# A change to a kernel

A Trainium2 kernel in raw Bass. Each change is traced through the code before it is run; then its result is given, and at the end why.

## The inputs

From the reference program:

~~~python
kernel_name = 'mk_cond_seq_d2_seqx_r2_78c132'
~~~

The reference program's inputs, by name, type and shape:

~~~text
x: float32 [4, 1024, 512]
cond_1024: float32 [4, 512]
L0_cond_ada_w: float32 [512, 3072]
L0_cond_ada_b: float32 [3072]
L0_cond_ssm_w1: float32 [512, 512]
L0_cond_ssm_b1: float32 [512]
L0_cond_ssm_w2: float32 [512, 512]
L0_cond_ssm_b2: float32 [512]
L0_cond_ff_w1: float32 [512, 1024]
L0_cond_ff_b1: float32 [1024]
L0_cond_ff_w2: float32 [1024, 512]
L0_cond_ff_b2: float32 [512]
L1_cond_ln_g: float32 [512]
L1_cond_ln_b: float32 [512]
L1_cond_Wg: float32 [512, 512]
L1_cond_bg: float32 [512]
L1_cond_Wb: float32 [512, 512]
L1_cond_bb: float32 [512]
L1_cond_Wqkv: float32 [1536, 512]
L1_cond_bqkv: float32 [1536]
L1_cond_Wp: float32 [512, 512]
L1_cond_bp: float32 [512]
L1_cond_W1: float32 [2048, 512]
L1_cond_b1: float32 [2048]
L1_cond_W2: float32 [512, 2048]
L1_cond_b2: float32 [512]
~~~

## The kernel

This version passes the check below. Parts that the changes do not touch are left out, as marked.

~~~python
from contextlib import ExitStack
import concourse.bass as bass
from concourse import mybir
P = 128
B, N, D = 4, 1024, 512
T = B * N
FF = 2 * D
H, HD = 16, 32
KT = D // P
FT = FF // P
CH = 512
NCH = T // CH
TT = CH // P
G = B * KT
# ... lines 15 to 20 stand in the diff
ALU = mybir.AluOpType
ACT = mybir.ActivationFunctionType
AX = mybir.AxisListType
SHIFT_MSA, SCALE_MSA, GATE_MSA, SHIFT_MLP, SCALE_MLP, GATE_MLP, GAMMA, BETA, SLN_S, SLN_T = range(10)
TURNED = (SCALE_MSA, SHIFT_MSA, SCALE_MLP, SHIFT_MLP, SLN_S, SLN_T)
SPREAD = (GATE_MSA, GATE_MLP, SLN_S, SLN_T)
# ... lines 27 to 29 left out
HI, LO = 0, 1
TERMS = ((HI, HI), (HI, LO), (LO, HI))
# ... lines 32 to 34 left out
def add_bias(pe, sh, out, row):
    at = BIAS_AT[row // 2]
    pe.matmul(out, sh.ones2[at:at + 2, :], sh.bias_rows[at:at + 2, row % 2, :], start=True, stop=False)
def split_product(pe, out, stationary, moving, start, stop):
    for n, (a, b) in enumerate(TERMS):
        last = pe.matmul(out, stationary(a), moving(b), start=start and n == 0, stop=stop and n == len(TERMS) - 1)
    return last
def wait_apart(eng, passed, waits):
# ... lines 43 to 48 stand in the diff
    with ExitStack() as ctx:
        def sb(name, shape, dt=F32):
            return ctx.enter_context(nc.sbuf_tensor(name, shape, dt))
        def sem(name):
            return ctx.enter_context(nc.semaphore(name))
        RING = 4
        mod_w = sb("mod_w", [P, RING, KT, D])
        cond = sb("cond", [P, KT, B])
        silu = sb("silu", [P, KT, B])
        rows = sb("rows", [B, 10, D])
        lngb4 = sb("lngb4", [B, 2, D])
        br_raw = sb("br_raw", [BIAS_AT[1] + 2, 2, D])
# ... lines 61 to 63 left out
        mv = sb("su_mv", [P, TT, 2])
        ve = sb("su_ve", [P, TT])
        rstd = sb("su_rstd", [P, TT])
        cond_loaded = sem("su_cond_loaded")
        consts_loaded = sem("su_consts_loaded")
        x_loaded = sem("su_x_loaded")
# ... lines 70 to 72 left out
        mod_w_loaded = [sem(f"su_mod_w_loaded{i}") for i in range(RING)]
# ... lines 74 to 89 left out
        def _(sp):
            for n in range(8):
                if n >= RING:
                    sp.wait_ge(row_ps_ready, n - RING + 1)
                src = ada_w[:, n * D:(n + 1) * D] if n < 6 else (wg_t if n == 6 else wb_t)
# ... lines 95 to 98 left out
        def _(act):
# ... lines 100 to 116 left out
        def _(pe):
            pe.wait_ge(silu_ready, 1)
            for n in range(8):
                pe.wait_ge(mod_w_loaded[n % RING], 16 * (n // RING + 1))
# ... lines 121 to 133 left out
        def _(dve):
# ... lines 135 to 137 left out
            for n, at in enumerate(BIAS_AT):
                pair = slice(at, at + 2)
                nc.vector.tensor_copy(br_hi[pair], br_raw[pair]).then_inc(br_step, 1)
                dve.wait_ge(br_step, n + 1)
                nc.vector.scalar_tensor_tensor(sh.bias_rows[pair], br_hi[pair].bitcast(F32), mask2[pair, 0:1], br_raw[pair], ALU.mult, ALU.add)
            dve.wait_ge(x_loaded, 16)
            for t in range(TT):
                nc.vector.bn_stats(stats[:, t, :], sh.xa[:, t, :]).then_inc(stats_ready, 1)
            for t in range(TT):
                dve.wait_ge(stats_ready, t + 1)
# ... lines 148 to 154 stand in the diff
                    w = (n - 3) // 2
                    dve.wait_ge(w_hi, w + 1)
                    split_in_place(nc.vector, sh, w).then_inc(w_lo, 1)
                dve.wait_ge(row_ps_ready, n + 1)
# ... lines 159 to 161 left out
            nc.vector.tensor_tensor(rows[:, SLN_S, :], rows[:, GAMMA, :], lngb4[:, 0, :], ALU.mult).then_inc(gb_step, 1)
            nc.vector.tensor_tensor(rows[:, SLN_T, :], rows[:, GAMMA, :], lngb4[:, 1, :], ALU.mult).then_inc(gb_step, 1)
# ... lines 164 to 168 left out
        def _(pool):
# ... lines 170 to 174 left out
            nc.gpsimd.tensor_tensor(ve[:], mv[:, :, 1], sh.eps[:, 0], ALU.add).then_inc(ve_ready, 1)
            pool.wait_ge(ve_ready, 2)
            nc.gpsimd.tensor_tensor(rstd[:], ve[:], sh.minus_half[:], ALU.pow).then_inc(rstd_ready, 1)
            pool.wait_ge(gb_step, 3)
            for i, row in enumerate(SPREAD):
                pool.dma_start(sh.rows_d[i], rows[:, row, :]).then_inc(rows_stored, 16)
# ... lines 181 to 184 left out
def l0_stage(nc, sh, x_in, wqkv):
    with ExitStack() as ctx:
        def sb(name, shape, dt=F32):
            return ctx.enter_context(nc.sbuf_tensor(name, shape, dt))
        def sem(name):
# ... lines 190 to 197 stand in the diff
        gate = sb("l0_gate", [P, 2, D])
        stats = sb("l0_stats", [P, 2, TT, 6])
        mv = sb("l0_mv", [P, 2, TT, 2])
        ve = sb("l0_ve", [P, 2, TT])
        rstd = sb("l0_rstd", [P, 2, TT])
        x_loaded = sem("l0_x_loaded")
        gate_loaded = [sem("l0_gate_msa_loaded"), sem("l0_gate_mlp_loaded")]
        xn_ready = [sem("l0_xn1_ready"), sem("l0_xn2_ready")]
        turned = [sem("l0_t1_done"), sem("l0_t2_done")]
# ... lines 207 to 210 left out
        l1_done = sem("l0_l1_done")
# ... lines 212 to 220 left out
        qkv_loaded = [sem(f"l0_qkv{c}_loaded") for c in range(3)]
# ... lines 222 to 242 left out
        block = ctx.enter_context(nc.Block())
        @block.sync
        def _(sp):
            def load_x(s):
                sp.dma_start(x[:], x_v[s]).then_inc(x_loaded, 16)
# ... lines 248 to 255 stand in the diff
                    if parity == 1:
                        load_gate(0, b_next)
                if not first:
                    store(s - 1, 1 - parity)
                    if parity == 0 and not last:
                        load_gate(1, b_next)
            def store(s, slot):
                sp.wait_ge(x2_ready, TT * (s + 1))
                sp.dma_start(x2_v[s], x1[:, slot]).then_inc(x1_free, 16)
            def load_qkv(c):
                dst = sh.w0_raw[:, LO, c, :].rearrange("p (k n) -> p k n", k=KT)
                sp.dma_start(dst, wqkv[c].rearrange("(k p) n -> p k n", p=P)).then_inc(qkv_loaded[c], 16)
# ... lines 268 to 285 left out
        def _(pe):
# ... lines 287 to 363 left out
        def _(act):
# ... lines 365 to 401 left out
        def _(dve):
            def hi_parts(u0, n, dst):
                for i in range(n):
                    dve.wait_ge(gt_full, u0 + i + 1)
                    nc.vector.tensor_copy(dst[:, HI, i, :], gt[:, i % 2, :]).then_inc(gt_hi, 1)
            def ln_stats(which, s, src):
                s = s - (1 - which)
                for t in range(TT):
                    nc.vector.bn_stats(stats[:, which, t, :], src[:, t, :]).then_inc(stats_ready[which], 1)
                for t in range(TT):
                    wait_apart(dve, sh.dve_passed, [(stats_ready[which], TT * s + t + 1)])
                    nc.vector.bn_aggr(mv[:, which, t, :], stats[:, which, t, :]).then_inc(mv_ready[which], 1)
            def ln_apply(which, s, src):
                dve.wait_ge(rstd_ready[which], s + which)
                for t in range(TT):
                    if which == 1 and not (isinstance(s, int) and s == 0):
                        dve.wait_ge(turned[which], TT * (s - 1) + t + 1)
                    nc.vector.tensor_scalar(xn[which][:, t, :], src[:, t, :], mv[:, which, t, 0:1], rstd[:, which, t:t + 1],
                                            ALU.subtract, ALU.mult).then_inc(xn_ready[which], 1)
            def residual(which, s, half, src, dst, done, ready):
                for t in range(TT):
                    dve.wait_ge(done, TT * s + t + 1)
                    nc.vector.tensor_tensor(half[t][:], half[t][:], gate[:, which, :], ALU.mult).then_inc(gated[which], 1)
                    dve.wait_ge(gated[which], TT * s + t + 1)
                    nc.vector.tensor_tensor(dst[:, t, :], half[t][:], src[:, t, :], ALU.add).then_inc(ready, 1)
# ... lines 427 to 429 left out
            def step(s, parity, b, b_prev, first, last):
                lo, hi = banks(parity, 0), banks(parity, 1)
                hi_parts(uses(s, U_L1), KT, ht)
                if first:
                    for n in range(2, 4):
# ... lines 435 to 451 stand in the diff
                if not last:
                    hi_parts(uses(s, U_T1), KT, nt)
                hi_parts(uses(s, U_F1 - (KT if last else 0)), FT, hf)
            nc.vector.memset(ve[:], 0.0).then_inc(x1_free, 32)
            hi_parts(uses(None, U_T1), KT, nt)
# ... lines 457 to 466 left out
        def _(pool):
# ... lines 468 to 472 left out
            def inv_std(which, s):
                s = s - (1 - which)
                pool.wait_ge(mv_ready[which], TT * (s + 1))
                nc.gpsimd.tensor_tensor(ve[:, which, :], mv[:, which, :, 1], sh.eps[:, 0], ALU.add).then_inc(ve_ready[which], 1)
                pool.wait_ge(ve_ready[which], s + 1)
                nc.gpsimd.tensor_tensor(rstd[:, which, :], ve[:, which, :], sh.minus_half[:], ALU.pow).then_inc(rstd_ready[which], 1)
# ... lines 479 to 497 left out
def qkv_stage(nc, sh):
    with ExitStack() as ctx:
        def sb(name, shape, dt=F32):
            return ctx.enter_context(nc.sbuf_tensor(name, shape, dt))
        def sem(name):
            return ctx.enter_context(nc.semaphore(name))
        NM = 2 * KT
        w = sh.w0[:, :, 0:3].rearrange("p a c (k n) -> p a c k n", k=KT)
        x = [sh.xa, sb("qk_x", [P, TT, D])]
        xn = sb("qk_xn", [P, TT, D])
        nt = sb("qk_nt", [P, 2, 2, KT, CH], F32R)
# ... lines 509 to 512 left out
        mv = sb("qk_mv", [P, TT, 2])
        ve = sb("qk_ve", [P, TT])
        rstd = sb("qk_rstd", [P, TT])
        x_loaded = [sem("qk_x_loaded0"), sem("qk_x_loaded1")]
# ... lines 517 to 519 left out
        turned = sem("qk_turned")
# ... lines 521 to 523 left out
        qk_free = sem("qk_qk_free")
# ... lines 525 to 530 left out
        def _(sp):
            def load_x(s, slot):
                sp.dma_start(x[slot][:], x_v[s]).then_inc(x_loaded[slot], 16)
            def step(b, half):
                s = 2 * b + half
                for m in range(NM):
                    sp.wait_ge(qk_lo, NM * s + m + 1)
                    dst = sh.qk_d[m // KT, :, KT * b + m % KT, :, half * CH:(half + 1) * CH]
                    sp.dma_start(dst.rearrange("h p n -> p h n"), qk[:, m].bitcast(F32)).then_inc(qk_free, 16)
            load_x(1, 1)
            with sp.Fori(0, B - 1) as b:
                for half in range(2):
# ... lines 543 to 551 stand in the diff
                if lo is not None:
                    pe.wait_ge(qk_lo, lo)
                for t in range(TT):
                    pe.wait_ge(xn_ready, TT * s + t + 1)
                    for k in range(KT):
                        last = pe.transpose(ps[k][:, t * P:(t + 1) * P], xn[:, t, k * P:(k + 1) * P], sh.ident[:])
                    last.then_inc(turned, 1)
            def step(s, parity, last):
                pe.wait_ge(gt_hi, KT * (s + 1))
                pe.wait_ge(gt_lo, KT * (s + 1))
                for m in range(NM):
# ... lines 563 to 570 left out
                for t in range(TT):
                    pe.wait_ge(qk_lo, NM * s + KT + t + 1)
# ... lines 573 to 585 left out
        def _(act):
# ... lines 587 to 620 left out
        def _(dve):
# ... lines 622 to 658 left out
        def _(pool):
            def inv_std(s):
                pool.wait_ge(mv_ready, TT * (s + 1))
                nc.gpsimd.tensor_tensor(ve[:], mv[:, :, 1], sh.eps[:, 1], ALU.add).then_inc(ve_ready, 1)
                pool.wait_ge(ve_ready, s + 1)
                nc.gpsimd.tensor_tensor(rstd[:], ve[:], sh.minus_half[:], ALU.pow).then_inc(rstd_ready, 1)
            def lo_parts(s, parity):
                for k in range(KT):
                    pool.wait_ge(gt_hi, KT * s + k + 1)
                    nc.gpsimd.tensor_tensor(nt[:, parity, LO, k, :], gt[:, k % 2, :],
                                            nt[:, parity, HI, k, :].bitcast(F32), ALU.subtract).then_inc(gt_lo, 1)
# ... lines 670 to 677 left out
                lo_parts(2 * b + 1, 1)
def attention_stage(nc, sh, wp_t):
    with ExitStack() as ctx:
        def sb(name, shape, dt=F32):
# ... lines 682 to 688 stand in the diff
        LEAD = 13
        SWITCH = STEPS - LEAD
# ... lines 691 to 698 stand in the diff
        av_sb = sb("at_av_sb", [P, QH, CH])
        den_sb = sb("at_den_sb", [P, QH, CH])
        rden = sb("at_rden", [P, QH, CH])
        out = sb("at_out", [P, QH, CH])
        mrow = sb("at_mrow", [P, QH, UNITS])
# ... lines 704 to 710 stand in the diff
        e_done, max_done = sem("at_e_done"), sem("at_max_done")
        neg_ready = sem("at_neg_ready")
        negt_done, negt_taken = sem("at_negt_done"), sem("at_negt_taken")
        av_done, av_taken = sem("at_av_done"), sem("at_av_taken")
        pair_ready = sem("at_pair_ready")
        den_done, den_taken = sem("at_den_done"), sem("at_den_taken")
        rden_ready = sem("at_rden_ready")
        out_ready = sem("at_out_ready")
        wp_loaded, wp_split = sem("at_wp_loaded"), sem("at_wp_split")
        out_free = [sem("at_out_free0"), sem("at_out_free1")]
        et = sh.ps[0:2]
# ... lines 722 to 738 stand in the diff
            whose, at = (g + 1, (slot + 1) % RING) if i >= SWITCH else (g, slot)
            n = 2 * ((i - SWITCH) % STEPS)
            return [(whose, at, (n + a) // UNITS, (n + a) % UNITS, QH * UNITS * whose + n + a) for a in range(2)]
        FIRST_UNITS = 2 * LEAD
# ... lines 743 to 756 stand in the diff
                for part in range(2):
                    dst = qs[96 + part:97 + part, slot, half].bitcast(F32).rearrange("o j (c q) -> o (j c) q", q=P)
                    sp.dma_start(dst, neg_t[part * UNITS:(part + 1) * UNITS, :]).then_inc(negm_loaded, 16)
            def store(g, half):
# ... lines 761 to 769 stand in the diff
                if with_next:
# ... lines 771 to 784 stand in the diff
                g, slot, half, u, n = unit
                j, c = u // TT, u % TT
                if keys == 0 and not (isinstance(n, int) and n < 2):
                    pe.wait_ge(max_done, n - 1)
                pe.matmul(e_ps[u % 2][:, keys, :], qs[0:96, slot, half, j, c * P:(c + 1) * P],
                          ks[0:96, slot, j, keys * CH:(keys + 1) * CH], start=True, stop=True).then_inc(e_done, 1)
            def turn_neg(g, half):
                pe.wait_ge(neg_ready, 2 * halves(g, half))
                if not (isinstance(g, int) and g == 0):
                    pe.wait_ge(den_taken, halves(g, half) - 2)
                pe.transpose(den_ps[0:2 * UNITS, 0:P], neg[:].rearrange("p a n -> p (a n)"), sh.ident[:]).then_inc(negt_done, 1)
            def energies(g, slot, i, j):
                if not (isinstance(g, int) and HG * (STEPS * g + i) + j < 2):
                    pe.wait_ge(exp_done, HG * (STEPS * g + i) + j - 1)
                pe.matmul(et[j % 2][:], ks[0:98, slot, j, (i % KC) * P:(i % KC + 1) * P],
                          qs[0:98, slot, i // KC, j, :], start=True, stop=True).then_inc(et_done, 1)
            def av(g, slot, i):
                kc = i % KC
                pe.wait_ge(exp_done, HG * (STEPS * g + i + 1))
                if kc == 0 and not (isinstance(g, int) and g == 0 and i == 0):
                    pe.wait_ge(av_taken, QH * g + i // KC)
                for j in range(HG):
                    rows = slice(HD * j, HD * (j + 1))
                    last = pe.matmul(av_ps[rows, :], v[:, slot, kc, rows], probs[:, kc % 4, j, :],
                                     start=kc == 0, stop=kc == KC - 1)
                last.then_inc(av_done, 1)
            def den(g, pair, turned=None):
                pe.wait_ge(pair_ready, PAIRS * g + pair + 1)
                n = pair % (KC // 2)
                if n == 0 and not (isinstance(g, int) and g == 0 and pair == 0):
                    pe.wait_ge(den_taken, QH * g + pair // (KC // 2))
                if turned is not None:
                    pe.wait_ge(negt_taken, turned)
                for j in range(HG):
                    rows = slice(HD * j, HD * (j + 1))
                    last = pe.matmul(den_ps[rows, :], sh.ones_col[:], psum2[:, pair % 2, j, :],
                                     start=n == 0, stop=n == KC // 2 - 1)
                last.then_inc(den_done, 1)
            def group(g, slot, nth=None, first=False, load=True, with_next=True):
                nxt = (slot + 1) % RING
                prev = (slot + 2) % RING
                for i in range(STEPS):
                    if i % KC == 0:
                        pe.wait_ge(negm_loaded, 32 * halves(g, i // KC))
                    if with_next and i == SWITCH:
                        pe.wait_ge(stack_loaded[nxt], LOADS * (nth + 1))
                    products = [(unit, keys) for unit in units_of_step(g, slot, i, with_next) for keys in range(2)]
                    if i % 2 == 1:
                        products += [(unit, 0) for unit in units_of_step(g, slot, i + 1, with_next)[0:1]]
                        behind = (1, 1, 1, 2)
                    elif first and i == 0:
                        behind = (2, 0, 1, 1)
                    else:
                        products = products[1:]
                        behind = (1, 0, 1, 1)
                    for j in range(HG):
                        energies(g, slot, i, j)
                        for product in products[sum(behind[:j]):sum(behind[:j + 1])]:
                            max_unit(*product)
                        if j == 1:
                            if i >= 1:
                                av(g, slot, i - 1)
                            elif not first:
                                av(g - 1, prev, STEPS - 1)
                    if i % 2 == 0:
                        if i >= 4:
                            turned = {4: halves(g, 1), 12: halves(g + 1, 0) if with_next else None}.get(i)
                            den(g, (i - 4) // 2, turned)
                        elif not first:
                            den(g - 1, PAIRS - 2 + i // 2)
                    if i == TURN[1]:
                        turn_neg(g, 1)
# ... lines 857 to 872 stand in the diff
                act.wait_ge(negt_done, halves(g, half))
                if not (isinstance(g, int) and g == 0 and half == 0):
                    act.wait_ge(negm_loaded, 32 * (halves(g, half) - 1))
                nc.scalar.copy(neg_t[:], den_ps[0:2 * UNITS, 0:P]).then_inc(negt_taken, 1)
            def take_av(g, half):
                act.wait_ge(av_done, STEPS * g + KC * (half + 1))
                if not (isinstance(g, int) and g == 0):
                    act.wait_ge(out_ready, halves(g, half) - 2)
                nc.scalar.activation(av_sb[:, half], av_ps[:], ACT.Copy, scale=SOFTMAX_SCALE).then_inc(av_taken, 1)
            def take_den(g, half):
                act.wait_ge(den_done, KC // 2 * halves(g, half))
                if not (isinstance(g, int) and g == 0):
                    act.wait_ge(rden_ready, PIECES * (halves(g, half) - 2))
                nc.scalar.copy(den_sb[:, half], den_ps[:]).then_inc(den_taken, 1)
            def group(g, slot, nth=None, first=False, load=True, with_next=True):
                for i in range(STEPS):
                    if not (first and i < 4):
                        act.wait_ge(av_done, STEPS * g + i - 3)
                        act.wait_ge(pair_ready, PAIRS * g + (i - 4) // 2 + 1)
                    for j in range(HG):
                        act.wait_ge(et_done, HG * (STEPS * g + i) + j + 1)
                        nc.scalar.activation(probs[:, i % 4, j, :], et[j % 2][:], ACT.Exp).then_inc(exp_done, 1)
                        if j == 1 and i == KC:
                            take_av(g, 0)
                        if j == 1 and i == 0 and not first:
                            take_av(g - 1, 1)
                    if i == 2 and not first:
                        take_den(g - 1, 1)
                    if i == KC + 2:
                        take_den(g, 0)
                    if i == TURN[1]:
                        take_neg(g, 1)
                    if with_next and i == TURN[0]:
                        take_neg(g + 1, 0)
            act.dma_start(wp_raw[:], wp_t.rearrange("(k p) n -> p k n", p=P)).then_inc(wp_loaded, 16)
            act.wait_ge(wp_loaded, 16)
            nc.scalar.copy(sh.wp[:, HI], wp_raw[:]).then_inc(wp_split, 1)
# ... lines 910 to 914 left out
        def _(dve):
            def take_max(g, slot, half, u, n):
                dve.wait_ge(e_done, 2 * (n + 1))
                nc.vector.tensor_reduce(mrow[:, half, u:u + 1], e_ps[u % 2], AX.XY, ALU.max).then_inc(max_done, 1)
            def negate_max(g, half):
                dve.wait_ge(max_done, UNITS * halves(g, half))
                if not (isinstance(g, int) and g == 0 and half == 0):
                    dve.wait_ge(negt_done, halves(g, half) - 1)
                nc.vector.tensor_scalar(neg[:, HI, :].bitcast(F32R), mrow[:, half], -1.0, None, ALU.mult).then_inc(neg_ready, 1)
                dve.wait_ge(neg_ready, 2 * halves(g, half) - 1)
                nc.vector.scalar_tensor_tensor(neg[:, LO, :], mrow[:, half], -1.0, neg[:, HI, :], ALU.mult, ALU.subtract).then_inc(neg_ready, 1)
            def invert(g, half, piece):
                if piece == 0:
                    dve.wait_ge(den_taken, halves(g, half))
                    if not (isinstance(g, int) and g == 0):
                        dve.wait_ge(out_ready, halves(g, half) - 2)
                cols = slice(piece * PC, (piece + 1) * PC)
                nc.vector.reciprocal(rden[:, half, cols], den_sb[:, half, cols]).then_inc(rden_ready, 1)
            def group(g, slot, nth=None, first=False, load=True, with_next=True):
                for i in range(STEPS):
                    units = units_of_step(g, slot, i, with_next)
# ... lines 936 to 942 stand in the diff
                        take_max(*unit)
                    if i == TURN[1] - 1:
                        negate_max(g, 1)
                    if with_next and i == TURN[0] - 1:
                        negate_max(g + 1, 0)
            nc.vector.memset(ks[96:98].bitcast(F32), 1.0).then_inc(ones_ready, 1)
# ... lines 949 to 962 stand in the diff
                pool.wait_ge(av_taken, halves(g, half))
                pool.wait_ge(rden_ready, PIECES * halves(g, half))
# ... lines 965 to 971 stand in the diff
                    if not (first and pair < 2):
                        pool.wait_ge(den_done, PAIRS * g + pair - 1)
                    a = 2 * pair % 4
                    nc.gpsimd.tensor_tensor(psum2[:, pair % 2], probs[:, a], probs[:, a + 1], ALU.add).then_inc(pair_ready, 1)
# ... lines 976 to 1004 stand in the diff
        stats_ready, mv_ready = sem("o_stats_ready"), sem("o_mv_ready")
        ve_ready, rstd_ready, shift_ready = sem("o_ve_ready"), sem("o_rstd_ready"), sem("o_shift_ready")
        neg_mean_ready = sem("o_neg_mean_ready")
        z_norm, z_scaled = sem("o_z_norm"), sem("o_z_scaled")
# ... lines 1009 to 1012 left out
        x_v = sh.x2_d.rearrange("(s t p) d -> s p t d", s=NCH, p=P)
        y_v = y_out.rearrange("(s t p) d -> s p t d", s=NCH, p=P)
        def chunks(eng, chunk):
# ... lines 1016 to 1024 left out
        def _(sp):
            def load_a(b, half):
                for k in range(KT):
                    sp.dma_start(a_f[:, half, k], sh.at_d[KT * b + k, :, half * CH:(half + 1) * CH]).then_inc(a_loaded[half], 16)
            def load_x(b, half):
                sp.dma_start(x[:, half], x_v[2 * b + half]).then_inc(x_loaded[half], 16)
            def load_st(b, half):
                for i in range(2):
                    sp.dma_start(st[:, half, i], sh.rows_d[2 + i, b].partition_broadcast(P)).then_inc(st_loaded[half], 16)
            def chunk(s, b, half, first=False, last=False):
                if not last:
                    sp.wait_ge(a_lo, (KT - 1) * (s + 1))
                    sp.wait_ge(a_lo_last, s + 1)
                    load_a(b + 1, half)
                    sp.wait_ge(h1_ready, TT * (s + 1))
                    load_x(b + 1, half)
                if not (isinstance(s, int) and s == 0):
                    store(s - 1, 1 - half)
                    if not (isinstance(s, int) and s == NCH - 1):
                        load_st(b + half, 1 - half)
# ... lines 1045 to 1054 stand in the diff
                sp.wait_ge(z_free[half], 16 * (B + 1))
        @block.tensor
        def _(pe):
            def chunk(s, b, half, first=False, last=False):
                if not first:
# ... lines 1060 to 1072 left out
        def _(act):
            def hi_parts(s, b, half, first):
                act.wait_ge(a_loaded[half], 16 * KT * (b + 1))
                if not first:
                    act.wait_ge(p_done, TT * (s - 1))
                for k in range(KT):
                    nc.scalar.copy(a_s[:, half, HI, k], a_f[:, half, k]).then_inc(a_hi, 1)
# ... lines 1080 to 1091 left out
        def _(dve):
# ... lines 1093 to 1095 left out
            def finish(s, half):
                for t in range(TT):
                    dve.wait_ge(z_scaled, TT * s + t + 1)
                    dve.wait_ge(h1t_ready, TT * s + t + 1)
                    nc.vector.tensor_tensor(z[:, half, t, :], z[:, half, t, :], h1[:, half, t, :], ALU.add).then_inc(y_ready, 1)
# ... lines 1101 to 1140 left out
        def _(pool):
# ... lines 1142 to 1146 left out
            def chunk(s, b, half, first=False, last=False):
# ... lines 1148 to 1159 left out
                for t in range(TT):
                    pool.wait_ge(z_norm, TT * s + t + 1)
                    nc.gpsimd.tensor_tensor(h1[:, half, t, :], h1[:, half, t, :], st[:, half, 1, :], ALU.add).then_inc(h1t_ready, 1)
# ... lines 1163 to 1165 left out
def build(nc, x, cond_t, ada_w, wg_t, wb_t, row_bias, lngb, colpack, biasrows, neg_mask, ident, w1, w2, fw1, fw2, wqkv, wp_t, y,
          stages=5):
    with ExitStack() as ctx:
        sh = Shared()
        def sb(name, shape, dt=F32):
            return ctx.enter_context(nc.sbuf_tensor(name, shape, dt))
        sh.psum = ctx.enter_context(nc.psum_tensor("banks", [P, 8, CH], F32))
        sh.ps = [sh.psum[:, i] for i in range(8)]
        sh.ident = sb("ident_sb", [P, P])
        sh.cols = sb("cols", [P, NCOL])
        sh.mod = sb("mod", [P, len(TURNED), KT, B])
        sh.ones2 = sb("ones2", [BIAS_AT[1] + 2, P], F32R)
        sh.bias_rows = sb("bias_rows", [BIAS_AT[1] + 2, 2, D], F32R)
        sh.ff_loaded = [ctx.enter_context(nc.semaphore(f"ff{n}_loaded")) for n in range(4)]
        sh.ones_col = sb("ones_col", [P, HD])
        sh.minus_half = sb("minus_half", [P, TT])
        sh.eps = sb("eps", [P, 2, TT])
        sh.act_passed, sh.dve_passed, sh.pe_passed = (ctx.enter_context(nc.semaphore(f"{e}_passed")) for e in ("act", "dve", "pe"))
        sh.biasrows_in = biasrows
        sh.rows_d = nc.dram_tensor("rows_scratch", [len(SPREAD), B, D], F32, kind="Internal").ap()
        sh.x2_d = nc.dram_tensor("x2_scratch", [T, D], F32, kind="Internal").ap()
        sh.qk_d = nc.dram_tensor("qk_scratch", [2, 2, G, P, N], F32, kind="Internal").ap()
        sh.v_d = nc.dram_tensor("v_scratch", [G, P, KC, P], F32, kind="Internal").ap()
        sh.at_d = nc.dram_tensor("attn_scratch", [G, P, N], F32, kind="Internal").ap()
# ... lines 1190 to 1206 stand in the diff
            out_stage(nc, sh, y)
def layout(i):
    import numpy as np
    a = {k: np.asarray(v) for k, v in i.items()}
    f = "L0_cond_", "L1_cond_"
    cols = lambda v: v.reshape(-1, P).T
    by_kind = a[f[1] + "Wqkv"].reshape(D, 3, D)
    b_kind = a[f[1] + "bqkv"].reshape(D, 3)
    out = {
        "x": a["x"].reshape(T, D),
        "cond_t": a["cond_1024"].T.reshape(KT, P, B).transpose(1, 0, 2),
# ... lines 1218 to 1244 left out
~~~

## The check

Each version is built for the chip and then run in the instruction-level simulator with its race detector on. The run must end, and the outputs must be finite and agree with the reference within bounds. A version can fail by a data race, a semaphore race, a deadlock, NaN or inf, wrong values, a read of memory that it has not written, or a refusal by the build. The simulator fills memory that was never written with NaN and refuses most reads of bytes that still belong to an earlier tile. The race detector takes semaphore waits and drains, with what follows from them, as order. Queue order serves between TensorE's matmuls and transposes, except in the row-tile case below; on another engine it does not order a compute instruction's write after an earlier compute instruction's read, whatever the distance. It also counts as data races, when nothing orders them, two engines on one PSUM bank and 32-partition quadrant, reads included; two matmuls from different row tiles of one tiling mode into one bank and quadrant; and two Pool instructions in which different Q7 cores both read or both write the same 16 partitions, the cores being counted from each operand's start partition. A wait on an engine's compute instruction covers its earlier compute instructions. Most reads of SBUF or PSUM bytes last written under another tensor's name are refused, padding included.

## Change 1, to the kernel above

~~~diff
--- before.py
+++ after.py
@@ -15,6 +15,8 @@
 HG = P // HD
 KC = N // P
 QH = N // CH
+RING = 3
+STACK_LOADS = 9
 L0_EPS, L1_EPS = 1e-6, 1e-5
 F32 = mybir.dt.float32
 F32R = mybir.dt.float32r
@@ -43,6 +45,23 @@
     for semaphore, value in waits:
         eng.wait_ge(semaphore, value)
     eng.sem_inc(passed, 1)
+def early(nc, *specs):
+    with ExitStack() as ctx:
+        return [ctx.enter_context(nc.sbuf_tensor(*spec)) for spec in specs]
+def load_stack(eng, sh, qs, ks, g, slot):
+    for row, part in enumerate((HI, LO, HI)):
+        src = sh.qk_d[1, part, g].rearrange("(j d) n -> d j n", d=HD)
+        eng.dma_start(ks[HD * row:HD * (row + 1), slot].bitcast(F32), src).then_inc(sh.stack_loaded[slot], 16)
+    for half in range(QH):
+        for row, part in enumerate((HI, HI, LO)):
+            src = sh.qk_d[0, part, g, :, half * CH:(half + 1) * CH].rearrange("(j d) n -> d j n", d=HD)
+            eng.dma_start(qs[HD * row:HD * (row + 1), slot, half].bitcast(F32), src).then_inc(sh.stack_loaded[slot], 16)
+def load_projection_input(eng, sh, a_f, x, st, b, half):
+    for k in range(KT):
+        eng.dma_start(a_f[:, half, k], sh.at_d[KT * b + k, :, half * CH:(half + 1) * CH]).then_inc(sh.a_loaded[half], 16)
+    eng.dma_start(x[:, half], sh.x2_d[b * N + half * CH:b * N + (half + 1) * CH].rearrange("(t p) d -> p t d", p=P)).then_inc(sh.x_loaded[half], 16)
+    for i in range(2):
+        eng.dma_start(st[:, half, i], sh.rows_d[2 + i, b].partition_broadcast(P)).then_inc(sh.st_loaded[half], 16)
 def split_in_place(eng, sh, n):
     return eng.tensor_tensor(sh.w0[:, LO, n, :], sh.w0_raw[:, LO, n, :], sh.w0[:, HI, n, :].bitcast(F32), ALU.subtract)
 def setup_stage(nc, sh, x_in, cond_t, ada_w, wg_t, wb_t, row_bias, lngb, colpack, neg_mask, ident_in, weights):
@@ -148,7 +167,7 @@
                 nc.vector.bn_aggr(mv[:, t, :], stats[:, t, :]).then_inc(mv_ready, 1)
             dve.wait_ge(rstd_ready, 1)
             for t in range(TT):
-                nc.vector.tensor_scalar(sh.xa[:, t, :], sh.xa[:, t, :], mv[:, t, 0:1], rstd[:, t:t + 1],
+                nc.vector.tensor_scalar(sh.xn1[:, t, :], sh.xa[:, t, :], mv[:, t, 0:1], rstd[:, t:t + 1],
                                         ALU.subtract, ALU.mult).then_inc(xn_ready, 1)
             for n in range(8):
                 if n in (3, 5):
@@ -190,8 +209,8 @@
             return ctx.enter_context(nc.semaphore(name))
         x = sh.xa
         x1 = sb("l0_x1", [P, 2, TT, D])
-        nt = sb("l0_nt", [P, 2, KT, CH], F32R)
-        xn = [x, sb("l0_xn", [P, TT, D])]
+        nt = sh.nt
+        xn = [sh.xn1, sb("l0_xn", [P, TT, D])]
         ht = sb("l0_ht", [P, 2, KT, CH], F32R)
         hf = sb("l0_hf", [P, 2, FT, CH], F32R)
         gt = sb("l0_gt", [P, 2, CH])
@@ -248,8 +267,6 @@
             def load_gate(which, b):
                 sp.dma_start(gate[:, which, :], sh.rows_d[which, b].partition_broadcast(P)).then_inc(gate_loaded[which], 16)
             def step(s, parity, b_next, first, last):
-                sp.wait_ge(turned[0], TT * (s + 1))
-                load_x(s)
                 if not last:
                     sp.wait_ge(x1_ready, TT * (s + 1))
                     load_x(s + 1)
@@ -435,17 +452,17 @@
                         dve.wait_ge(ff_hi, n - 1)
                         split_in_place(nc.vector, sh, n).then_inc(ff1_lo, 1)
                 dve.wait_ge(gate_loaded[0], 16 * (b + 1))
-                dve.wait_ge(x_loaded, 16 * (2 * s + 1))
                 dve.wait_ge(x1_free, 16 * (s + 1))
                 residual(0, s, hi, x, x1[:, parity], l2_done, x1_ready)
                 dve.wait_ge(x1_ready, TT * (s + 1))
                 ln_stats(1, s, x1[:, parity])
                 ln_apply(1, s, x1[:, parity])
                 if not last:
-                    dve.wait_ge(x_loaded, 16 * (2 * s + 2))
+                    dve.wait_ge(x_loaded, 16 * (s + 1))
                     ln_stats(0, s + 1, x)
                 hi_parts(uses(s, U_T2), KT, ht)
                 if not last:
+                    dve.wait_ge(l1_done, KT * (s + 1))
                     ln_apply(0, s + 1, x)
                 if not first:
                     second_residual(s - 1, 1 - parity, lo, b_prev)
@@ -543,9 +560,12 @@
                     sp.wait_ge(xn_ready, TT * (2 * b + half + 1))
                     load_x(2 * b + half + 2, half)
                     step(b, half)
+            sp.wait_ge(qk_free, 16 * NM * 3)
+            load_stack(sp, sh, sh.early_qs, sh.early_ks, 0, RING - 1)
             step(B - 1, 0)
             step(B - 1, 1)
             sp.wait_ge(qk_free, 16 * NM * (NCH + 1))
+            sp.wait_ge(sh.stack_loaded[RING - 1], 16 * STACK_LOADS)
         @block.tensor
         def _(pe):
             def turn(s, lo=0):
@@ -682,7 +702,6 @@
             return ctx.enter_context(nc.sbuf_tensor(name, shape, dt))
         def sem(name):
             return ctx.enter_context(nc.semaphore(name))
-        RING = 3
         STEPS = QH * KC
         PAIRS = STEPS // 2
         UNITS = HG * TT
@@ -691,8 +710,9 @@
         TURN = (SWITCH + KC, SWITCH)
         PIECES = KC
         PC = CH // PIECES
-        qs = sb("at_qs", [P, RING, QH, HG, CH], F32R)
-        ks = sb("at_ks", [P, RING, HG, N], F32R)
+        sh.projection_tiles = early(nc, *PROJECTION_TILES)
+        sb("at_stacks_place", [P, 2 * RING * HG * N])
+        qs, ks = sh.early_qs, sh.early_ks
         v = sb("at_v", [P, RING, KC, P])
         probs = sb("at_probs", [P, 4, HG, CH])
         psum2 = sb("at_pair", [P, 2, HG, CH])
@@ -704,7 +724,7 @@
         neg = sb("at_neg", [P, 2, UNITS])
         neg_t = sb("at_neg_t", [2 * UNITS, P])
         wp_raw = sb("at_wp_raw", [P, KT, D])
-        stack_loaded = [sem(f"at_stack_loaded{i}") for i in range(RING)]
+        stack_loaded = sh.stack_loaded
         negm_loaded = sem("at_negm_loaded")
         ones_ready = sem("at_ones_ready")
         et_done, exp_done = sem("at_et_done"), sem("at_exp_done")
@@ -722,17 +742,17 @@
         e_ps = [sh.psum[:, 2:4], sh.psum[:, 4:6]]
         av_ps, den_ps = sh.ps[6], sh.ps[7]
         SOFTMAX_SCALE = float(D) ** -0.5
-        LOADS = 16 * 10
+        LOADS = 16 * (STACK_LOADS + 1)
         def halves(g, h):
             return QH * g + h + 1
         def groups(eng, group):
-            group(0, 0, nth=0, first=True)
+            group(0, 2, nth=0, first=True)
             with eng.Fori(0, 4) as k:
                 for i in range(RING):
-                    group(3 * k + i + 1, (i + 1) % RING, nth=k + (i + 2) // RING)
-            group(13, 1, nth=4)
-            group(14, 2, nth=5, load=False)
-            group(15, 0, load=False, with_next=False)
+                    group(3 * k + i + 1, i, nth=k + (i + 2) // RING)
+            group(13, 0, nth=4)
+            group(14, 1, nth=5, load=False)
+            group(15, 2, load=False, with_next=False)
         def units_of_step(g, slot, i, with_next):
             if i >= SWITCH and not with_next:
                 return []
@@ -743,14 +763,10 @@
         block = ctx.enter_context(nc.Block())
         @block.sync
         def _(sp):
-            def load_stack(g, slot):
-                for row, part in enumerate((HI, LO, HI)):
-                    src = sh.qk_d[1, part, g].rearrange("(j d) n -> d j n", d=HD)
-                    sp.dma_start(ks[HD * row:HD * (row + 1), slot].bitcast(F32), src).then_inc(stack_loaded[slot], 16)
-                for half in range(QH):
-                    for row, part in enumerate((HI, HI, LO)):
-                        src = sh.qk_d[0, part, g, :, half * CH:(half + 1) * CH].rearrange("(j d) n -> d j n", d=HD)
-                        sp.dma_start(qs[HD * row:HD * (row + 1), slot, half].bitcast(F32), src).then_inc(stack_loaded[slot], 16)
+            def load_group(g, slot):
+                load_stack(sp, sh, qs, ks, g, slot)
+                load_v(g, slot)
+            def load_v(g, slot):
                 sp.dma_start(v[:, slot], sh.v_d[g]).then_inc(stack_loaded[slot], 16)
             def place_neg(g, slot, half):
                 sp.wait_ge(negt_taken, halves(g, half))
@@ -761,9 +777,16 @@
                 sp.wait_ge(out_ready, halves(g, half))
                 sp.dma_start(sh.at_d[g, :, half * CH:(half + 1) * CH], out[:, half]).then_inc(out_free[half], 16)
             def group(g, slot, nth=None, first=False, load=True, with_next=True):
+                if not with_next:
+                    sp.wait_ge(av_done, STEPS * g)
+                    for half in range(QH):
+                        sp.wait_ge(out_free[half], 16 * (KT + 1))
+                    a_f, x, _, st = sh.projection_tiles
+                    for half in range(QH):
+                        load_projection_input(sp, sh, a_f, x, st, 0, half)
                 if not first and load:
                     sp.wait_ge(av_done, STEPS * g)
-                    load_stack(g + 2, (slot + 2) % RING)
+                    load_group(g + 2, (slot + 2) % RING)
                 place_neg(g, slot, 1)
                 if not first:
                     store(g - 1, 0)
@@ -771,14 +794,18 @@
                     place_neg(g + 1, (slot + 1) % RING, 0)
                 if not first:
                     store(g - 1, 1)
-            for g in range(RING):
-                load_stack(g, g)
-            place_neg(0, 0, 0)
+            load_v(0, RING - 1)
+            load_group(1, 0)
+            place_neg(0, RING - 1, 0)
+            load_group(2, 1)
             groups(sp, group)
             for half in range(QH):
                 store(G - 1, half)
             for half in range(QH):
                 sp.wait_ge(out_free[half], 16 * (G + 1))
+                sp.wait_ge(sh.a_loaded[half], 16 * KT)
+                sp.wait_ge(sh.x_loaded[half], 16)
+                sp.wait_ge(sh.st_loaded[half], 32)
         @block.tensor
         def _(pe):
             def max_unit(unit, keys):
@@ -857,16 +884,20 @@
                     if with_next and i == TURN[0]:
                         turn_neg(g + 1, 0)
             pe.wait_ge(ones_ready, 1)
-            pe.wait_ge(stack_loaded[0], LOADS)
+            pe.wait_ge(stack_loaded[RING - 1], 16 * STACK_LOADS)
             for n in range(FIRST_UNITS):
                 if n == UNITS + 2:
                     turn_neg(0, 0)
                 for keys in range(2):
-                    max_unit((0, 0, n // UNITS, n % UNITS, n), keys)
+                    max_unit((0, RING - 1, n // UNITS, n % UNITS, n), keys)
+            pe.wait_ge(stack_loaded[RING - 1], LOADS)
             groups(pe, group)
-            av(G - 1, 0, STEPS - 1)
+            av(G - 1, RING - 1, STEPS - 1)
             den(G - 1, PAIRS - 2)
-            den(G - 1, PAIRS - 1)
+            for n in (2, 3):
+                for j in range(HG):
+                    last = pe.matmul(den_ps[HD * j:HD * (j + 1), :], sh.ones_col[:], probs[:, n, j, :], start=False, stop=n == 3)
+            last.then_inc(den_done, 1)
         @block.scalar
         def _(act):
             def take_neg(g, half):
@@ -936,7 +967,8 @@
                     for unit in units[0:1]:
                         take_max(*unit)
                     if i >= 12:
-                        invert(g, 0, i - 12)
+                        for piece in ([i - 12] if with_next else [2 * (i - 12), 2 * (i - 12) + 1]):
+                            invert(g, 0, piece)
                     elif not first:
                         invert(g - 1, *((1, i - 4) if i >= 4 else (0, i + 4)))
                     for unit in units[1:2]:
@@ -949,14 +981,17 @@
             nc.vector.memset(rden[:], 1.0).then_inc(out_free[0], 16)
             nc.vector.memset(den_sb[:], 1.0).then_inc(out_free[1], 16)
             for n in range(FIRST_UNITS):
-                take_max(0, 0, n // UNITS, n % UNITS, n)
+                take_max(0, RING - 1, n // UNITS, n % UNITS, n)
                 if n == UNITS - 1:
                     negate_max(0, 0)
             groups(dve, group)
-            for piece in range(4, PIECES):
-                invert(G - 1, 0, piece)
             for piece in range(PIECES):
                 invert(G - 1, 1, piece)
+            dve.wait_ge(rden_ready, PIECES * halves(G - 1, 1))
+            dve.wait_ge(av_taken, halves(G - 1, 1))
+            dve.wait_ge(out_free[1], 16 * G)
+            dve.wait_ge(out_ready, halves(G - 1, 0))
+            nc.vector.tensor_tensor(out[:, 1], av_sb[:, 1], rden[:, 1], ALU.mult).then_inc(out_ready, 1)
         @block.gpsimd
         def _(pool):
             def finish(g, half):
@@ -965,7 +1000,7 @@
                 pool.wait_ge(out_free[half], 16 * (g + 1))
                 nc.gpsimd.tensor_tensor(out[:, half], av_sb[:, half], rden[:, half], ALU.mult).then_inc(out_ready, 1)
             def group(g, slot, nth=None, first=False, load=True, with_next=True):
-                for pair in range(PAIRS):
+                for pair in range(PAIRS if with_next else PAIRS - 1):
                     if pair in (1, 5) and not first:
                         finish(g - 1, pair // 4)
                     pool.wait_ge(exp_done, HG * (STEPS * g + 2 * pair + 2))
@@ -976,29 +1011,27 @@
             pool.wait_ge(wp_split, 1)
             nc.gpsimd.tensor_tensor(sh.wp[:, LO], wp_raw[:], sh.wp[:, HI].bitcast(F32), ALU.subtract)
             groups(pool, group)
-            for half in range(QH):
-                finish(G - 1, half)
+            finish(G - 1, 0)
+PROJECTION_TILES = (("o_a", [P, 2, KT, CH], F32), ("o_x", [P, 2, TT, D], F32), ("o_as", [P, 2, 2, KT, CH], F32R),
+                    ("o_st", [P, 2, 2, D], F32))
+PROJECTION_WORDS = 2 * KT * CH + 2 * TT * D + 2 * 2 * D + 2 * 2 * KT * CH
 def out_stage(nc, sh, y_out):
     with ExitStack() as ctx:
         def sb(name, shape, dt=F32):
             return ctx.enter_context(nc.sbuf_tensor(name, shape, dt))
         def sem(name):
             return ctx.enter_context(nc.semaphore(name))
-        a_f = sb("o_a", [P, 2, KT, CH])
-        a_s = sb("o_as", [P, 2, 2, KT, CH], F32R)
-        x = sb("o_x", [P, 2, TT, D])
+        sb("o_tiles_place", [P, PROJECTION_WORDS])
+        a_f, x, a_s, st = sh.projection_tiles
         h1 = sb("o_h1", [P, 2, TT, D])
         z = sb("o_z", [P, 2, TT, D])
-        st = sb("o_st", [P, 2, 2, D])
         stats = sb("o_stats", [P, TT, 6])
         mv = sb("o_mv", [P, TT, 2])
         ve = sb("o_ve", [P, TT])
         rstd = sb("o_rstd", [P, TT])
         neg_mean = sb("o_neg_mean", [P, TT])
         shift = sb("o_shift", [P, TT])
-        a_loaded = [sem("o_a_loaded0"), sem("o_a_loaded1")]
-        x_loaded = [sem("o_x_loaded0"), sem("o_x_loaded1")]
-        st_loaded = [sem("o_st_loaded0"), sem("o_st_loaded1")]
+        a_loaded, x_loaded, st_loaded = sh.a_loaded, sh.x_loaded, sh.st_loaded
         a_hi, a_lo, a_lo_last = sem("o_a_hi"), sem("o_a_lo"), sem("o_a_lo_last")
         p_done = sem("o_p_done")
         h1_ready = sem("o_h1_ready")
@@ -1045,10 +1078,6 @@
             def store(s, half):
                 sp.wait_ge(y_ready, TT * (s + 1))
                 sp.dma_start(y_v[s], z[:, half]).then_inc(z_free[half], 16)
-            for half in range(2):
-                load_a(0, half)
-                load_x(0, half)
-                load_st(0, half)
             chunks(sp, chunk)
             store(NCH - 1, 1)
             for half in range(2):
@@ -1190,17 +1219,25 @@
         weights = [w1.rearrange("(k p) n -> p k n", p=P), w2.rearrange("(k p) n -> p k n", p=P)]
         weights += [fw1[256 * i:256 * (i + 1)].rearrange("(k p) n -> p k n", p=P) for i in range(2)]
         weights += [fw2[512 * i:512 * (i + 1)].rearrange("(k p) n -> p k n", p=P) for i in range(2)]
+        sh.stack_loaded = [ctx.enter_context(nc.semaphore(f"stack_loaded{i}")) for i in range(RING)]
+        sh.a_loaded, sh.x_loaded, sh.st_loaded = ([ctx.enter_context(nc.semaphore(f"o_{n}_loaded{i}")) for i in range(2)]
+                                                  for n in ("a", "x", "st"))
+        sh.early_qs, sh.early_ks = early(nc, ("early_qs", [P, RING, QH, HG, CH], F32R), ("early_ks", [P, RING, HG, N], F32R))
         with ExitStack() as l0:
             with nc.sbuf_tensor("l0_weights_raw", [P, 2, 6, 2048], F32) as raw:
                 sh.w0_raw = raw
             sh.w0 = l0.enter_context(nc.sbuf_tensor("l0_weights", [P, 2, 6, 2048], F32R))
             sh.xa = l0.enter_context(nc.sbuf_tensor("chunk_in", [P, TT, D], F32))
-            setup_stage(nc, sh, x, cond_t, ada_w, wg_t, wb_t, row_bias, lngb, colpack, neg_mask, ident, weights)
-            if stages >= 2:
-                l0_stage(nc, sh, x, wqkv)
+            with ExitStack() as first:
+                with nc.sbuf_tensor("l0_nt_raw", [P, 2, TT, D], F32) as raw:
+                    sh.xn1 = raw[:, LO]
+                sh.nt = first.enter_context(nc.sbuf_tensor("l0_nt", [P, 2, KT, CH], F32R))
+                setup_stage(nc, sh, x, cond_t, ada_w, wg_t, wb_t, row_bias, lngb, colpack, neg_mask, ident, weights)
+                if stages >= 2:
+                    l0_stage(nc, sh, x, wqkv)
             if stages >= 3:
                 qkv_stage(nc, sh)
-        sh.wp = sb("wp", [P, 2, KT, D], F32R)
+        sh.wp = ctx.enter_context(nc.sbuf_tensor("wp", [P, 2, KT, D], F32R, side="right"))
         if stages >= 4:
             attention_stage(nc, sh, wp_t)
         if stages >= 5:
~~~

### Trace

1. Hunks in order.
- Globals `RING = 3`, `STACK_LOADS = 9`; helpers `early`, `load_stack`, `load_projection_input`.
- Setup: the first normalised chunk goes to `sh.xn1` instead of in place in `sh.xa`.
- l0: `nt = sh.nt`, `xn[0] = sh.xn1`; SP loses the `turned[0]` wait and the reload of x; DVE loses one `x_loaded` wait, changes another and gains `l1_done`.
- qkv SP: loads group 0's stack into slot 2, with waits on `qk_free` and `stack_loaded[2]`.
- Attention: `early_qs`/`early_ks` under a place holder, rotated slots, projection loads in group 15, last denominator pair from `probs`, last half finished on DVE.
- Out stage: tiles from `sh.projection_tiles`, first loads removed.
- Build: new semaphores, the `l0_nt_raw` alias, `wp` on the right side.

2. Addresses of the early stacks. `early_qs` is 3·2·4·512·4 = 49152 B and `early_ks` 3·4·1024·4 = 49152 B, together 98304. `l0_weights` is 2·6·2048·4 = 98304, on the same base once `early` exits. Slot 2 of qs is bytes 32768..49151, which is `w0[HI, 4:6]`; slot 2 of ks is 81920..98303, which is `w0[LO, 4:6]`. Does qkv still use those? It takes `sh.w0[:, :, 0:3]` only, so the early DMA misses its weights. In attention, `at_stacks_place` is 2·3·4·1024·4 = 98304 at the same base, because `wp` has left the left side. Closed by `0:3` and by the equal base.

3. Is group 0 in DRAM before it is loaded? Group 0 is b = 0, steps 0 and 1. The final wait `16 * NM * (NCH + 1)` shows one initial credit of 128, so `16 * NM * 3` = 384 is 128 plus two steps of 8 stores. Could later stores fill the count? SP has already passed `sp.wait_ge(qk_lo, ...)` for step 5. `qk[:, m]` has a single buffer, so its step 5 writers must follow the stores of earlier steps; their exact wait lines are left out. On what is printed the first two steps lie far behind. The 9 loads (3 for ks, 6 for qs) give 144, and SP waits for that before the stage ends. No fault appears.

4. Slot and count rotation. Group g uses slot (g+2)%3: 0→2, 1→0, 2→1, 3→2, 13→0, 14→1, 15→2. The loop's `group(3*k+i+1, i, nth=k+(i+2)//RING)` gives for g = 1 nth 0 (slot 1's first load), g = 2 nth 1 (slot 2's second), g = 3 nth 1 (slot 0's second). Group 13 waits 5·160 on slot 1 (groups 2, 5, 8, 11, 14); group 14 waits 6·160 on slot 2 (0, 3, 6, 9, 12, 15). Slot 2's first 160 is 144 early plus 16 from `load_v(0, RING - 1)`. All counts agree.

5. Start of attention. SP issues `load_v(0, 2)` and `load_group(1, 0)`, then `place_neg(0, 2, 0)` waits for `negt_taken`. Can that block? PE needs `ones_ready` and 144, already met, then runs maxima in slot 2 and `turn_neg(0, 0)` at n = 18. Neither v nor group 2 is needed for that. PE's wait for 160 comes after and v was issued first. No cycle.

6. Projection loads in group 15. Offsets: `o_a` 0..16383 is qs slot 0; `o_x` to 32767 is qs slot 1; `o_as` 32768..65535 is qs slot 2 and ks slot 0; `o_st` 65536..73727 is the first half of ks slot 1. Only `o_a`, `o_x`, `o_st` are loaded early, over groups 13 and 14. SP first waits `av_done` ≥ 16·15 = 240, met by `av(14, 1, 15)`, issued by PE in group 15 after every energy product of group 14. The Trainium skill, on TensorE, states that matmuls start and complete in program order, so those reads have ended. Remaining PE reads use slot 2; `with_next` False gives no next units. The earlier stack DMAs, the ones memset and the negm DMAs were all awaited by PE first. `o_as` is written only in the out stage.

7. The DRAM side: `at_d[0..3]` for b = 0 needs groups 0..3. `out_free[half]` ≥ 16·5 = 80 is 16 from the memset plus four stores. The DMA skill page warns of two DMAs sharing one count in flight; here `pool.wait_ge(out_free[half], 16 * (g + 1))` precedes the result that the next store takes, so stores of one half are serial. `x2_d[b*N + half*CH ...]` equals `x_v[2*b+half]`. Final counts 64, 16 and 32 match 4, 1 and 2 DMAs. Closed.

8. Does SP's wait for 240 stall group 15? PE reaches that `av` at i = 0, j = 1; it needs negm for half 0, placed by SP in group 14. `place_neg(15, 2, 1)` comes after. No cycle.

9. Last denominator. Pair 7 has a = 14 % 4 = 2, so `probs[:, 2]` and `probs[:, 3]` are steps 14 and 15. `av(G - 1, RING - 1, 15)` waited for all their exponentials. `start=False` continues pair 4's group; `stop` falls on n = 3; one `den_done` increment gives 128. Pool stops at pair 6, so `pair_ready` ends at 127, which `den(15, 6)` wants; ACT's highest wait is 120 + 6. `finish(14, 1)` at pair 5 is still inside the range.

10. Last inversions. In group 15, i = 12..15 gives pieces 0..7 of half 0. Piece 0 waits `den_taken` 31, from ACT at i = 10, and `out_ready` 29. The tail inverts half 1, waits on its own `rden_ready` 256, `av_taken` 32, `out_free[1]` 256 (16 + 15 stores) and `out_ready` 31. Then DVE makes 32, ordered after Pool's 31, so no semaphore ambiguity. Does `out_free[1]` depend on DVE? `store(14, 1)` needs `finish(14, 1)`, whose pieces DVE did at i = 4..11. Closed. Both SBUF inputs start at partition 0.

11. l0 alias. `xn1` is the LO half of `l0_nt`: 4·512·4 = 8192 B each way. Three hazards. First, the LO parts overwrite `xn1` while transposes read it: PE's and ACT's lines are left out, but `turned` counts per t (`TT * (s - 1) + t + 1` guards row t), and a `gt` block holds all four t, so it is full only after the reads of the rows it replaces. Second, `ln_apply(0, s+1)` overwrites LO of chunk s: `dve.wait_ge(l1_done, KT * (s + 1))` now precedes it, and `hi_parts(uses(s, U_L1), ...)` had already consumed L1's output. Third, names: each read, raw for transposes and `l0_nt` for products, follows a write under its own name.

12. x is no longer overwritten, so one load per chunk. At s = 0 SP waits `x1_ready` 4 and loads chunk 1, making 16 = 16·(0+1); at s = 6 it reaches 112 = 16·7. Chunk 0 came from setup. The load follows the residual's last read of x, and that wait covers the earlier `ln_apply` reads. `residual(s+1)` relies on the `x_loaded` wait DVE passed in the previous step. Closed.

13. Build. `PROJECTION_WORDS` is 4096 + 4096 + 2048 + 8192 = 18432 words = 73728 B, the tiles' sum. Setup grows by 16384 B: 98304 + 8192 + 16384 + 32768 + 20480 + 8192 = 184320 plus smaller tiles, well below 208 KiB as far as printed. Attention and out stage merely move `wp`. Whether `side="right"` is accepted rests on the builder; nothing printed speaks against it.

14. Weighing. No fault was met. The riskiest new access is the load of `o_a`, `o_x` and `o_st` over live stack slots, closed by `sp.wait_ge(av_done, STEPS * g)`; next is `xn1` over `nt` LO, closed by the `l1_done` wait. The residual doubt sits in the left-out l0 lines. The forecast is a pass.

Verdict before the run: it passes the check (chance of passing: 80 in 100).

### Result

The version passed the check.

## Why change 1 passed

A near version read memory that it had not written, or went out of bounds:

~~~text
RuntimeError: Attempt to read data for sbuf tensor at_qs (id: 58) accessed memory that's potentially conflicting with
  - early_qs (line 50, 
~~~

From that version to this one:

~~~diff
--- before.py
+++ after.py
@@ -711,7 +711,7 @@
         PIECES = KC
         PC = CH // PIECES
-        early_inputs = [t for n, t in enumerate(early(nc, *PROJECTION_TILES)) if n != 2]
-        qs = sb("at_qs", [P, RING, QH, HG, CH], F32R)
-        ks = sb("at_ks", [P, RING, HG, N], F32R)
+        sh.projection_tiles = early(nc, *PROJECTION_TILES)
+        sb("at_stacks_place", [P, 2 * RING * HG * N])
+        qs, ks = sh.early_qs, sh.early_ks
         v = sb("at_v", [P, RING, KC, P])
         probs = sb("at_probs", [P, 4, HG, CH])
@@ -782,6 +782,7 @@
                     for half in range(QH):
                         sp.wait_ge(out_free[half], 16 * (KT + 1))
+                    a_f, x, _, st = sh.projection_tiles
                     for half in range(QH):
-                        load_projection_input(sp, sh, *early_inputs, 0, half)
+                        load_projection_input(sp, sh, a_f, x, st, 0, half)
                 if not first and load:
                     sp.wait_ge(av_done, STEPS * g)
@@ -1012,6 +1013,7 @@
             groups(pool, group)
             finish(G - 1, 0)
-PROJECTION_TILES = (("_a", [P, 2, KT, CH], F32), ("_x", [P, 2, TT, D], F32), ("_as", [P, 2, 2, KT, CH], F32R),
-                    ("_st", [P, 2, 2, D], F32))
+PROJECTION_TILES = (("o_a", [P, 2, KT, CH], F32), ("o_x", [P, 2, TT, D], F32), ("o_as", [P, 2, 2, KT, CH], F32R),
+                    ("o_st", [P, 2, 2, D], F32))
+PROJECTION_WORDS = 2 * KT * CH + 2 * TT * D + 2 * 2 * D + 2 * 2 * KT * CH
 def out_stage(nc, sh, y_out):
     with ExitStack() as ctx:
@@ -1020,5 +1022,6 @@
         def sem(name):
             return ctx.enter_context(nc.semaphore(name))
-        a_f, x, a_s, st = (sb("o" + name, shape, dt) for name, shape, dt in PROJECTION_TILES)
+        sb("o_tiles_place", [P, PROJECTION_WORDS])
+        a_f, x, a_s, st = sh.projection_tiles
         h1 = sb("o_h1", [P, 2, TT, D])
         z = sb("o_z", [P, 2, TT, D])
~~~

The easiest place to break was group 0's early stack. The qkv stage writes slot 2 through `sh.early_qs` and `sh.early_ks`, and attention reads those bytes later. The deciding rule is the check's own, confirmed by the message for this read: most reads of SBUF or PSUM bytes last written under another tensor's name are refused.

The line that keeps it right is `qs, ks = sh.early_qs, sh.early_ks`. Writer and reader share a name, while `sb("at_stacks_place", ...)` reserves the same 98304 bytes so that `v` and the later tensors stay clear.

The near version had `qs = sb("at_qs", ...)` and `ks = sb("at_ks", ...)` at that base. Its message reports a read of `at_qs` conflicting with `early_qs`. The reader is not named; it is likely the first `max_unit` on slot 2, which reads what `load_stack` wrote under `early_qs`.

The addresses agreed there too, so the refusal is one of names; a chip run of it is not run.

The rest holds as printed. 384 on `qk_free` is the credit of 128 plus two steps of 128. 144 plus 16 from `load_v` makes 160. The projection loads overwrite slots 0 and 1 only after `sp.wait_ge(av_done, STEPS * g)`, 240.

The trace in hindsight. The forecast was right. Step 2 comes nearest to the deciding point: it proves equal bases, 98304 bytes each. Equal addresses did not suffice, though, since the near version had them and was refused. Step 2 never says that `qs` and `ks` are now the early tensors themselves. Step 11 tests names only for the l0 alias, and step 6 does not test them for the projection tiles.

Step 3 rested on the left-out `qk` writers, step 11 on left-out l0 lines and step 13 on the builder. The pass settles the doubts about `side="right"`, space and the l0 alias for the check only.

To carry over. When a load is moved ahead into an earlier stage by giving one place two allocations, check that the later reads use the very tensor that the load wrote, besides equal addresses and waits.
